# Modulation table `mods` in the fused adaLN attention and MLP kernel: table width, its initialisation, and the `constants` semaphore counts

A Trainium2 kernel in raw Bass, reviewed for correctness before it was run.

## The reference

~~~python
import numpy as np
import jax
import jax.numpy as jnp
def _softmax(x, axis=-1):
    return jax.nn.softmax(x, axis=axis)
def _gelu(x):
    return jax.nn.gelu(x, approximate=True)
def _silu(x):
    return jax.nn.silu(x)
def _sigmoid(x):
    return jax.nn.sigmoid(x)
def _layernorm(x, axis=-1, eps=1e-05):
    m = jnp.mean(x, axis=axis, keepdims=True)
    v = jnp.var(x, axis=axis, keepdims=True)
    return (x - m) / jnp.sqrt(v + eps)
def _scatter_add(tgt, idx, src, axis=0):
    return tgt.at[idx].add(src)
def _segment_sum(src, seg, n):
    return jax.ops.segment_sum(src, seg, n)
kernel_name = 'mk_adaln_d1_jaxref_r8_aaa1b8'
def setup_inputs(seed: int=0):
    np.random.seed(seed)
    _w = jnp.asarray
    def _L0_attn_setup():
        import math
        import jax, jax.numpy as jnp
        import numpy as np
        B, S, D, H, DH = (2, 256, 256, 16, 128)
        def _alibi_slopes(n):
            def pow2(m):
                start = 2 ** (-2 ** (-(math.log2(m) - 3)))
                return [start * start ** i for i in range(m)]
            if math.log2(n).is_integer():
                return pow2(n)
            c = 2 ** math.floor(math.log2(n))
            return pow2(c) + _alibi_slopes(2 * c)[0::2][:n - c]
        def _alibi_mask(n_heads, q_len, kv_len):
            slopes = jnp.asarray(np.array(_alibi_slopes(n_heads), dtype=np.float32))
            bias = slopes[:, None, None] * jnp.arange(kv_len, dtype=jnp.float32)[None, None, :]
            i = jnp.arange(q_len)[:, None]
            j = jnp.arange(kv_len)[None, :]
            causal = jnp.where(j > i, -jnp.inf, 0.0).astype(jnp.float32)
            return causal[None, :, :] + bias
        key = jax.random.key(seed)
        k1, k2, k3, k4, k5 = jax.random.split(key, 5)
        scale = 1.0 / math.sqrt(D)
        return {'resid_pre': jax.random.normal(k1, (B, S, D), dtype=jnp.float32), 'Wq': jax.random.normal(k2, (H * DH, D), dtype=jnp.float32) * scale, 'Wk': jax.random.normal(k3, (H * DH, D), dtype=jnp.float32) * scale, 'Wv': jax.random.normal(k4, (H * DH, D), dtype=jnp.float32) * scale, 'Wo': jax.random.normal(k5, (D, H * DH), dtype=jnp.float32) * scale}
    _L0_attn_in = _L0_attn_setup()
    def _L0_ffn_setup():
        import jax, jax.numpy as jnp
        import numpy as np
        def _sparsify_2to4(h):
            B, S, I = h.shape
            g = h.reshape(B, S, I // 4, 4)
            a = jnp.abs(g)
            _, idx = jax.lax.top_k(a, 2)
            pos = jnp.arange(4)
            mask = (pos == idx[..., 0:1]) | (pos == idx[..., 1:2])
            return (g * mask.astype(g.dtype)).reshape(B, S, I)
        key = jax.random.key(seed)
        k1, k2, k3, k4 = jax.random.split(key, 4)
        B, S, H, I = (4, 256, 256, 1024)
        x = jax.random.normal(k1, (B, S, H), dtype=jnp.float32)
        w_gate = jax.random.normal(k2, (H, I), dtype=jnp.float32) / np.sqrt(H)
        w_up = jax.random.normal(k3, (H, I), dtype=jnp.float32) / np.sqrt(H)
        w_down = jax.random.normal(k4, (I, H), dtype=jnp.float32) / np.sqrt(I)
        return {'x': x, 'w_gate': w_gate, 'w_up': w_up, 'w_down': w_down}
    _L0_ffn_in = _L0_ffn_setup()
    _L0_c = _w((lambda *s: np.random.randn(*s).astype(np.float32) * 0.05)(8, 256))
    _L0_wmod = _w((lambda *s: np.random.randn(*s).astype(np.float32) * 0.05)(256, 6 * 256) * 256 ** (-0.5))
    _d = {'L0_attn_resid_pre': _L0_attn_in['resid_pre'], 'L0_attn_Wq': _L0_attn_in['Wq'], 'L0_attn_Wk': _L0_attn_in['Wk'], 'L0_attn_Wv': _L0_attn_in['Wv'], 'L0_attn_Wo': _L0_attn_in['Wo'], 'L0_ffn_w_gate': _L0_ffn_in['w_gate'], 'L0_ffn_w_up': _L0_ffn_in['w_up'], 'L0_ffn_w_down': _L0_ffn_in['w_down'], 'L0_c': _L0_c, 'L0_wmod': _L0_wmod}
    _x0 = _d['L0_attn_resid_pre']
    _d['L0_attn_resid_pre'] = jax.random.normal(jax.random.fold_in(jax.random.key(seed), 1), (8, 512, 256), dtype=_x0.dtype)
    del _x0
    return _d
def reference(L0_attn_resid_pre, L0_attn_Wq, L0_attn_Wk, L0_attn_Wv, L0_attn_Wo, L0_ffn_w_gate, L0_ffn_w_up, L0_ffn_w_down, L0_c, L0_wmod):
    def _L0_attn_ref(resid_pre, Wq, Wk, Wv, Wo):
        import math
        import jax, jax.numpy as jnp
        import numpy as np
        B, S, D, H, DH = (2, 256, 256, 16, 128)
        def _alibi_slopes(n):
            def pow2(m):
                start = 2 ** (-2 ** (-(math.log2(m) - 3)))
                return [start * start ** i for i in range(m)]
            if math.log2(n).is_integer():
                return pow2(n)
            c = 2 ** math.floor(math.log2(n))
            return pow2(c) + _alibi_slopes(2 * c)[0::2][:n - c]
        def _alibi_mask(n_heads, q_len, kv_len):
            slopes = jnp.asarray(np.array(_alibi_slopes(n_heads), dtype=np.float32))
            bias = slopes[:, None, None] * jnp.arange(kv_len, dtype=jnp.float32)[None, None, :]
            i = jnp.arange(q_len)[:, None]
            j = jnp.arange(kv_len)[None, :]
            causal = jnp.where(j > i, -jnp.inf, 0.0).astype(jnp.float32)
            return causal[None, :, :] + bias
        b, s, d = resid_pre.shape
        q = (resid_pre @ Wq.T).reshape(b, s, H, DH)
        k = (resid_pre @ Wk.T).reshape(b, s, H, DH)
        v = (resid_pre @ Wv.T).reshape(b, s, H, DH)
        scores = jnp.einsum('bqhd,bkhd->bhqk', q, k) / math.sqrt(DH)
        scores = jnp.clip(scores, -1024.0, 1024.0)
        scores = scores + _alibi_mask(H, s, s)[None]
        attn = jax.nn.softmax(scores.astype(jnp.float32), axis=-1).astype(q.dtype)
        z = jnp.einsum('bhqk,bkhd->bqhd', attn, v)
        out = jnp.einsum('bqhd,ohd->bqo', z, Wo.reshape(d, H, DH))
        return out
    def _L0_ffn_ref(x, w_gate, w_up, w_down):
        import jax, jax.numpy as jnp
        import numpy as np
        def _sparsify_2to4(h):
            B, S, I = h.shape
            g = h.reshape(B, S, I // 4, 4)
            a = jnp.abs(g)
            _, idx = jax.lax.top_k(a, 2)
            pos = jnp.arange(4)
            mask = (pos == idx[..., 0:1]) | (pos == idx[..., 1:2])
            return (g * mask.astype(g.dtype)).reshape(B, S, I)
        h = jax.nn.silu(jnp.einsum('bsh,hi->bsi', x, w_gate)) * jnp.einsum('bsh,hi->bsi', x, w_up)
        h_sparse = _sparsify_2to4(h)
        return jnp.einsum('bsi,ih->bsh', h_sparse, w_down)
    x = L0_attn_resid_pre
    mod = (_silu(L0_c) @ L0_wmod).reshape(L0_c.shape[0], 6, 1, -1)
    sa, ca, ga, sb, cb, gb = (mod[:, 0], mod[:, 1], mod[:, 2], mod[:, 3], mod[:, 4], mod[:, 5])
    ga = (2 * (ga >= 0) - 1) * jnp.maximum(jnp.abs(ga), 0.25)
    gb = (2 * (gb >= 0) - 1) * jnp.maximum(jnp.abs(gb), 0.25)
    h = _layernorm(x, axis=-1) * (1 + ca) + sa
    x = x + ga * _L0_attn_ref(h, L0_attn_Wq, L0_attn_Wk, L0_attn_Wv, L0_attn_Wo)
    h = _layernorm(x, axis=-1) * (1 + cb) + sb
    x = x + gb * _L0_ffn_ref(h, L0_ffn_w_gate, L0_ffn_w_up, L0_ffn_w_down)
    return x
_drawn_inputs = setup_inputs
def setup_inputs(seed=0):
    import zlib
    import numpy as np
    out = dict(_drawn_inputs(seed))
    spreads = {}
    factors = {}
    for name, (base, spread) in spreads.items():
        noise = np.random.default_rng([zlib.crc32(name.encode()), seed]).standard_normal(out[name].shape)
        drawn = base * np.exp(spread * noise) if base else spread * noise
        out[name] = jnp.asarray(drawn.astype(out[name].dtype))
    for name, factor in factors.items():
        out[name] = (out[name] * factor).astype(out[name].dtype)
    return out
~~~

## The kernel before

This version passed the check below.

Parts that the change does not touch are left out, as marked.

~~~python
import math
from contextlib import ExitStack
import numpy as np
import concourse.bass as bass
from concourse import mybir
F32 = mybir.dt.float32
F32R = mybir.dt.float32r
BF16 = mybir.dt.bfloat16
ACT = mybir.ActivationFunctionType
ALU = mybir.AluOpType
P = 128
B, S, D = 8, 512, 256
H, DH = 16, 128
HD = H * DH
I = 1024
KT = D // P
TT = S // P
GROUP = 4
CT = I // P // GROUP
LN_EPS = 1e-5
CLIP = 1024.0
MASKED = -1e30
SA, CA, GA, SB, CB, GB = range(6)
SLOPE = [float(np.float32((2 ** (-2 ** (-(math.log2(H) - 3)))) ** (h + 1))) for h in range(H)]
AREA = {3: 0, 2: 512, 0: 896, 1: 1024}
BANKS = [[3], [2, 0], [1]]
BANK_COLS = [(0, 512), (512, 1024), (1024, 1280)]
BLOCK_ORDER = [3, 2, 0, 1]
WIDTH = {i: P * (i + 1) for i in range(TT)}
KEY_AREA = {j: AREA[TT - 1 - j] for j in range(TT)}
KEY_BANKS = [[TT - 1 - i for i in blocks] for blocks in BANKS]
TRI = 1280
# ... lines 33 to 37 left out
RING = 6
# ... lines 39 to 57 left out
PRE_USES = [("ln", 0), ("ln", 1), ("q", 0), ("k", 0), ("v", H - 2), ("v", H - 1)] + slot_uses(0, first=True)
USES = sum([slot_uses(h) for h in list(range(1, H)) + [0]], [])
LAST_USES = sum([slot_uses(h, last=True) for h in range(1, H)], []) + [("z", H - 1), ("h2", 0), ("h2", 1)]
PER_BATCH = len(USES)
assert PER_BATCH % RING == 0
PRE_USE = {u: n for n, u in enumerate(PRE_USES)}
USE = {u: n for n, u in enumerate(USES)}
LAST_USE = {u: n for n, u in enumerate(LAST_USES)}
LAST = B - 1
PRE = None
# ... lines 68 to 87 left out
def attention_phase(nc, x, cT, wmod, wqT, wkT, wvT, woT, wg, wu, attn_T, mods, shared):
    with ExitStack() as ctx:
        def sb(name, shape, dt):
            return ctx.enter_context(nc.sbuf_tensor(name, shape, dt))
        def sem(name):
            return ctx.enter_context(nc.semaphore(name))
# ... lines 94 to 110 left out
        MOD_CHUNKS = 3
# ... lines 112 to 129 left out
        out_ps = [ctx.enter_context(nc.psum_tensor(f"out_ps{i}", [P, S], F32)) for i in range(KT)]
        ring = [ctx.enter_context(nc.psum_tensor(f"ring{i}", [P, 512], F32)) for i in range(RING)]
# ... lines 132 to 140 left out
        mods_steps = sem("mods_steps")
        constants = sem("constants")
        x_loaded = sem("x_loaded")
        stats_steps = sem("stats_steps")
# ... lines 145 to 158 left out
        gate_picked = sem("gate_picked")
        out_taken = sem("out_taken")
        attn_loaded = sem("attn_loaded")
        gate_up_staged = [sem(f"gate_up_staged{i}") for i in range(2)]
# ... lines 163 to 165 left out
        W_ORDER = [(w, c) for w in range(3) for c in (0, 2)] + [(w, c) for w in range(3) for c in (1, 3)] \
            + [(3, c) for c in range(4)]
        FIRST = 6
        CHUNKS = len(W_ORDER)
        IN_SLOT = CHUNKS - 6
        BUFFER = [n % 3 for n in range(FIRST)] + [(n + 3) % 4 for n in range(IN_SLOT - FIRST)] \
            + [(3, 0, 1)[n % 3] for n in range(CHUNKS - IN_SLOT)]
        USED_BEFORE = [max([m for m in range(n) if BUFFER[m] == BUFFER[n]], default=None) for n in range(CHUNKS)]
        ROUND = [BUFFER[:n + 1].count(BUFFER[n]) for n in range(CHUNKS)]
        gate_up_stage = [stage[3], stage[1]]
        gate_up_chunks = [(w, k, 1024 * m) for m, w in enumerate((wg, wu)) for k in range(KT)]
        def gate_up_chunk(n, s):
            _, k, start = gate_up_chunks[n]
            return wv[s][:, k, start:start + 1024]
        def weight_chunk(n, s):
            w, c = W_ORDER[n]
            return weights[w][1][s][:, :, :].rearrange("p a n -> p (a n)")[:, c * 1024:(c + 1) * 1024]
        def ring_as(use, like):
            bank = ring[use % RING]
            return bank[:, :].rearrange("p (t n) -> p t n", t=2) if len(like.shape) == 3 else bank[:, 0:like.shape[1]]
        def slope_scale(h):
            return 1.0 / (math.sqrt(DH) * SLOPE[h])
        block = ctx.enter_context(nc.Block())
        @block.sync
        def _(sp):
            sp.dma_start(c_sb[:, :, :], cT).then_inc(c_loaded, 16)
            sp.dma_start(xin[:, :, :], x[0].rearrange("(t p) d -> p t d", p=P)).then_inc(x_loaded, 16)
            for n, (w, c) in enumerate(W_ORDER):
                if USED_BEFORE[n] is not None:
                    sp.wait_ge(stage_free, USED_BEFORE[n] + 1)
                elif n >= FIRST:
                    sp.wait_ge(mods_summed, MOD_CHUNKS)
                sp.dma_start(stage[BUFFER[n]], weights[w][0][:, c * 1024:(c + 1) * 1024]).then_inc(staged[BUFFER[n]], 16)
                if n < MOD_CHUNKS:
                    if n == 2:
                        sp.wait_ge(mods_summed, 1)
                    sp.dma_start(mod_stage[n][:, :, :], wmod[:, :, n * 512:(n + 1) * 512]).then_inc(mod_staged[n], 16)
            def step(b, load):
                if load:
                    sp.wait_ge(hT_ready, 2 * b + 2)
                    sp.dma_start(xin[:, :, :],
                                 x[bass.ds(b + 1, 1)].rearrange("o (t p) d -> p (o t) d", p=P)).then_inc(x_loaded, 16)
                sp.wait_ge(out_taken, KT * (b + 2))
                sp.dma_start(attn_T[bass.ds(b, 1)].rearrange("o (k p) n -> p (o k) n", p=P),
                             out_T[:, :, :]).then_inc(out_T_free, 16)
            def load_gate_up(n):
                w, k, _ = gate_up_chunks[n]
                sp.dma_start(gate_up_stage[n % 2], w[:, k * 1024:(k + 1) * 1024]).then_inc(gate_up_staged[n % 2], 16)
            with sp.Fori(0, B - 1) as b:
                step(b, True)
            sp.wait_ge(hT_ready, KT * B)
            sp.dma_start(xin[:, :, :], x[0].rearrange("(t p) d -> p t d", p=P)).then_inc(x_loaded, 16)
            sp.wait_ge(out_T_free, 32)
            sp.dma_start(h_full[:, :, :], attn_T[0].rearrange("(k p) n -> p k n", p=P)).then_inc(attn_loaded, 16)
            sp.wait_ge(out_T_free, 16 * B)
            load_gate_up(0)
            load_gate_up(1)
            for n in (2, 3):
                sp.wait_ge(gate_up_freed[n % 2], 1)
                load_gate_up(n)
            sp.wait_ge(out_taken, KT * (B + 1))
            sp.dma_start(attn_T[B - 1].rearrange("(k p) n -> p k n", p=P), out_T[:, :, :]).then_inc(out_T_free, 16)
        @block.gpsimd
        def _(pool):
            pool.memset(row_sum[:, :], 0.0).then_inc(out_T_free, 16)
            pool.memset(minus_half[:, :], -0.5).then_inc(constants, 1)
            pool.memset(mods[:, :, :], 0.0).then_inc(constants, 1)
            pool.memset(ident[:, :], 0.0).then_inc(constants, 1)
            pool.iota(key_pos[:, 0:512], pattern=[[1, 512]], base=0, channel_multiplier=0,
                      allow_small_or_imprecise_dtypes=True).then_inc(constants, 1)
            pool.wait_ge(constants, 4)
            pool.affine_select(out=ident[:, :], in_=ident[:, :], compare_op=ALU.not_equal, fill=1.0, base=0,
                               pattern=[[-1, P]], channel_multiplier=1).then_inc(constants, 1)
            for i in range(TT - 1):
                pool.tensor_copy(key_pos[:, AREA[i]:AREA[i] + WIDTH[i]], key_pos[:, 0:WIDTH[i]]).then_inc(constants, 1)
            pool.wait_ge(constants, 8)
            for i in range(TT):
                diag = key_pos[:, AREA[i] + P * i:AREA[i] + P * (i + 1)]
                pool.affine_select(out=diag, in_=diag, compare_op=ALU.is_ge, fill=MASKED, base=0,
                                   pattern=[[-1, P]], channel_multiplier=1).then_inc(constants, 1)
            def layernorm(count, src=xin):
                wait_alone(pool, stats_ready, count)
                pool.tensor_scalar(var_eps[:, :], mv[:, :, 1], LN_EPS, 1.0, ALU.add, ALU.mult).then_inc(norm_steps, 1)
                pool.tensor_scalar(neg_mean[:, :], mv[:, :, 0], -1.0, 1.0, ALU.mult, ALU.mult).then_inc(norm_steps, 1)
                pool.wait_ge(norm_steps, 4 * count - 2)
                pool.tensor_tensor(rstd[:, :], var_eps[:, :], minus_half[:, :], ALU.pow).then_inc(norm_steps, 1)
                pool.wait_ge(norm_steps, 4 * count - 1)
                pool.tensor_tensor(shift[:, :], neg_mean[:, :], rstd[:, :], ALU.mult).then_inc(norm_steps, 1)
                wait_alone(pool, norm_steps, 4 * count)
                for t in range(TT):
                    pool.tensor_scalar(xin[:, t, :], src[:, t, :], rstd[:, t:t + 1], shift[:, t:t + 1],
                                       ALU.mult, ALU.add).then_inc(x_normed, 1)
            def slot(b, h):
                heads = heads_before(b, h)
                for n, i in enumerate(BLOCK_ORDER):
                    if n in (0, 3):
                        wait_alone(pool, inv_ready, heads * 2 + (1 if n == 0 else 2))
                    blk = probs[:, AREA[i]:AREA[i] + WIDTH[i]]
                    pool.tensor_scalar(blk, blk, row_inv[:, n:n + 1], 1.0, ALU.mult, ALU.mult).then_inc(probs_ready, 1)
                if h == 3 + TT and b is not LAST:
                    layernorm(b + 2)
                if h == H - 2 and b is not LAST:
                    h_lo(b + 2)
            def h_lo(count, ks=range(KT)):
                for k in ks:
                    pool.wait_ge(hT_hi, KT * (count - 1) + k + 1)
                    pool.tensor_tensor(hT[1][:, k, :], h_full[:, k, :], hT[0][:, k, :].bitcast(F32),
                                       ALU.subtract).then_inc(hT_ready, 1)
            def gate_up_lo(n):
                pool.wait_ge(gate_up_hi, n + 1)
                pool.tensor_tensor(gate_up_chunk(n, 1), gate_up_stage[0], gate_up_chunk(n, 0).bitcast(F32), ALU.subtract)\
                    .then_inc(gate_up_freed[0], 1)
            layernorm(1)
            h_lo(1)
            slot(PRE, 0)
            with pool.Fori(0, LAST) as b:
                for h in range(1, H):
                    slot(b, h)
                slot(b, 0)
            for h in range(1, H):
                slot(LAST, h)
                if h == H - 2:
                    gate_up_lo(0)
            layernorm(B + 1, x1_first)
            gate_up_lo(2)
            h_lo(B + 1, [0])
        @block.scalar
        def _(act):
            act.wait_ge(c_loaded, 16)
            act.activation(c_exp[:, :, :], c_sb[:, :, :], ACT.Exp, scale=-1.0).then_inc(c_exp_done, 1)
            def weight_hi(ns):
                for n in ns:
                    act.wait_ge(staged[BUFFER[n]], 16 * ROUND[n])
# ... lines 299 to 343 left out
            hi(PRE, ("v", H - 2), v[0][:, 0, 0:2, :])
            hi(PRE, ("v", H - 1), v[0][:, 0, 2:4, :])
            slot(PRE, 0)
            def pick_gates(b):
                act.wait_ge(out_taken, KT * (b + 1))
                act.copy(gate_now[:, :], mods[:, 2 * GA:2 * GA + 2, bass.ds(b, 1)]
                         .rearrange("p m o -> p (m o)")).then_inc(gate_picked, 1)
            def take_out(b):
                act.wait_ge(out_summed, b + 1)
                act.wait_ge(out_T_free, 16 * b + 16)
                act.wait_ge(gate_picked, b + 1)
                act.activation(out_T[:, 0, :], out_ps[0][:, :], ACT.Copy, scale=gate_now[:, 0:1]).then_inc(out_taken, 1)
                act.activation(out_T[:, 1, :], out_ps[1][:, :], ACT.Copy, scale=gate_now[:, 1:2]).then_inc(out_taken, 1)
            with act.Fori(0, LAST) as b:
                pick_gates(b)
                for h in range(1, H):
                    slot(b, h)
                slot(b, 0)
                take_out(b)
            pick_gates(LAST)
            for h in range(1, H):
                if h == H - 1:
                    gate_up_his(1)
                slot(LAST, h)
            gate_up_his(2)
            hi(LAST, ("z", H - 1), zT[0][:, :])
            gate_up_his(3)
            h_hi(LAST, "h2")
            act.wait_ge(gate_up_freed[0], 2)
            take_out(LAST)
        @block.vector
        def _(dve):
            dve.wait_ge(c_exp_done, 1)
            dve.tensor_scalar(c_exp[:, :, :], c_exp[:, :, :], 1.0, None, ALU.add).then_inc(c_steps, 1)
            dve.wait_ge(c_steps, 1)
            dve.reciprocal(c_exp[:, :, :], c_exp[:, :, :]).then_inc(c_steps, 1)
            dve.wait_ge(c_steps, 2)
            dve.tensor_tensor(c_silu[:, :, :], c_sb[:, :, :], c_exp[:, :, :], ALU.mult).then_inc(c_ready, 1)
            def weight_lo(ns):
                for n in ns:
                    dve.wait_ge(stage_hi, n + 1)
                    dve.tensor_tensor(weight_chunk(n, 1), stage[BUFFER[n]], weight_chunk(n, 0).bitcast(F32),
                                      ALU.subtract).then_inc(stage_free, 1)
            def statistics(count, tiles=range(TT), src=xin):
                if tiles[0] == 0:
                    dve.wait_ge(x_loaded, 16 * count)
                for t in tiles:
                    dve.bn_stats(bn[:, t, :], src[:, t, :]).then_inc(stats_steps, 1)
            def mean_and_variance(count):
                wait_alone(dve, stats_steps, TT * count)
                for t in range(TT):
                    last = dve.bn_aggr(mv[:, t, :], bn[:, t, :])
                last.then_inc(stats_ready, 1)
            statistics(1)
            mean_and_variance(1)
            weight_lo(range(0, 4))
            dve.wait_ge(mods_summed, MOD_CHUNKS)
            dve.wait_ge(constants, 4)
            dve.tensor_copy(mods[:, :, 0:B], out_ps[0][:, 0:12 * B].rearrange("p (m b) -> p m b", b=B)).then_inc(out_taken, KT)
            dve.wait_ge(out_taken, KT)
            for k in (CA, CB):
                m = mods[:, 2 * k:2 * k + 2, 0:B]
                dve.tensor_scalar(m, m, 1.0, None, ALU.add).then_inc(mods_steps, 1)
            for n, k in enumerate((GA, GB)):
                m = mods[:, 2 * k:2 * k + 2, 0:B]
                dve.tensor_scalar(mod_sign[:, :, :], m, 0.0, 2.0, ALU.is_ge, ALU.mult).then_inc(mods_steps, 1)
                dve.scalar_tensor_tensor(out=mod_abs[:, :, :], in0=m, scalar=-1.0, in1=m, op0=ALU.mult,
                                         op1=ALU.max).then_inc(mods_steps, 1)
                dve.wait_ge(mods_steps, 4 + 4 * n)
                dve.tensor_scalar(mod_abs[:, :, :], mod_abs[:, :, :], 0.25, None, ALU.max).then_inc(mods_steps, 1)
                dve.wait_ge(mods_steps, 5 + 4 * n)
                dve.scalar_tensor_tensor(out=m, in0=mod_sign[:, :, :], scalar=-1.0, in1=mod_abs[:, :, :],
                                         op0=ALU.add, op1=ALU.mult).then_inc(mods_steps, 1)
                dve.wait_ge(mods_steps, 6 + 4 * n)
            def gate_up_lo(n):
                dve.wait_ge(gate_up_hi, n + 1)
                dve.tensor_tensor(gate_up_chunk(n, 1), gate_up_stage[1], gate_up_chunk(n, 0).bitcast(F32), ALU.subtract)\
                   .then_inc(gate_up_freed[1], 1)
            def first_residual():
                dve.wait_ge(x_loaded, 16 * (B + 1))
                for n in range(KT):
                    static, number = ring_use(LAST, ("ln", n))
                    dve.wait_ge(ring_filled, number + 1)
                    dve.tensor_tensor(x1_first[:, 2 * n:2 * n + 2, :], ring[static % RING][:, :].rearrange("p (t d) -> p t d", t=2),
                                      xin[:, 2 * n:2 * n + 2, :], ALU.add).then_inc(ring_freed, 1)
            def modulate(b, batch, count, kind="ln", factor=CA, shift_by=SA):
                dve.tensor_copy(mod_ln[:, 0:2], mods[:, 2 * factor:2 * factor + 2, batch].rearrange("p m o -> p (m o)"))\
                   .then_inc(mod_picked, 1)
                dve.tensor_copy(mod_ln[:, 2:4], mods[:, 2 * shift_by:2 * shift_by + 2, batch].rearrange("p m o -> p (m o)"))\
                   .then_inc(mod_picked, 1)
                dve.wait_ge(mod_picked, 2 * count)
                for k in range(KT):
                    static, number = ring_use(b, (kind, k))
                    dve.wait_ge(ring_filled, number + 1)
                    dve.tensor_scalar(h_full[:, k, :], ring[static % RING][:, :], mod_ln[:, k:k + 1],
                                      mod_ln[:, 2 + k:3 + k], ALU.mult, ALU.add).then_inc(ring_freed, 1)
            def lo(b, key, parts, scale=None):
                static = ring_use(b, key)[0]
                dve.wait_ge(ring_hi, hi_count(b, key))
                if scale is None:
                    dve.tensor_tensor(parts[1], ring_as(static, parts[1]), parts[0].bitcast(F32),
                                      ALU.subtract).then_inc(ring_freed, 1)
                else:
                    dve.scalar_tensor_tensor(out=parts[1], in0=ring_as(static, parts[1]), scalar=scale,
                                             in1=parts[0].bitcast(F32), op0=ALU.mult,
                                             op1=ALU.subtract).then_inc(ring_freed, 1)
            def slot(b, h):
                heads = heads_before(b, h)
                limit = CLIP / SLOPE[h]
                for n, (start, end) in enumerate(BANK_COLS):
                    static, number = ring_use(b, ("s", h, n))
                    dve.wait_ge(ring_filled, number + 1)
                    dve.tensor_scalar(probs[:, start:end], ring[static % RING][:, 0:end - start],
                                      limit, -limit, ALU.min, ALU.max).then_inc(ring_freed, 1)
                    wait_alone(dve, ring_freed, number + 1)
                    for i in BANKS[n]:
                        blk = probs[:, AREA[i]:AREA[i] + WIDTH[i]]
                        dve.tensor_tensor_reduce(blk, blk, key_pos[:, AREA[i]:AREA[i] + WIDTH[i]], -SLOPE[h], 3e38,
                                                 ALU.add, ALU.min, neg_max[:, i:i + 1]).then_inc(max_ready, 1)
                if b is PRE:
                    weight_lo([IN_SLOT, IN_SLOT + 1])
                dve.wait_ge(exp_done, heads * TT + 3)
                dve.reciprocal(row_inv[:, 0:3], row_sum[:, 0:3]).then_inc(inv_ready, 1)
                if b is not PRE:
                    lo(b, ("z", previous_head(h)), [t[:, :] for t in zT])
                dve.wait_ge(exp_done, heads * TT + TT)
                dve.reciprocal(row_inv[:, 3:4], row_sum[:, 3:4]).then_inc(inv_ready, 1)
                last = b is LAST
                if not (last and h == H - 1):
                    lo(b, ("q", next_head(h)), [t[:, :] for t in qT], slope_scale(next_head(h)))
                    lo(b, ("k", next_head(h)), [t[:, :] for t in kT])
                if h == H - 2 and not last:
                    modulate(b, bass.ds(b + 1, 1), b + 2)
                if h == H - 2 and last:
                    first_residual()
                if h == H - 1 and last:
                    dve.wait_ge(ring_freed, ring_use(LAST, ("ln", 1))[1] + 1)
                    statistics(B + 1, src=x1_first)
                    mean_and_variance(B + 1)
                    gate_up_lo(1)
                for key, pair, half in v_halves(h, last):
                    lo(b, key, [t[:, pair % 2, half:half + 2, :] for t in v])
                if b is PRE:
                    weight_lo([IN_SLOT + 2, IN_SLOT + 3])
                for n, (start, end) in enumerate(BANK_COLS):
                    lo(b, ("t", h, n), [t[:, start:end] for t in pT])
                if b is PRE:
                    weight_lo([IN_SLOT + 4, IN_SLOT + 5])
                if 3 <= h < 3 + TT and not last:
                    statistics(b + 2, [h - 3])
                if h == 3 + TT and not last:
                    mean_and_variance(b + 2)
            modulate(PRE, slice(0, 1), 1)
            weight_lo(range(4, IN_SLOT))
            lo(PRE, ("q", 0), [t[:, :] for t in qT], slope_scale(0))
            lo(PRE, ("k", 0), [t[:, :] for t in kT])
            lo(PRE, ("v", H - 2), [t[:, 0, 0:2, :] for t in v])
            lo(PRE, ("v", H - 1), [t[:, 0, 2:4, :] for t in v])
            dve.wait_ge(constants, 12)
            slot(PRE, 0)
            with dve.Fori(0, LAST) as b:
                for h in range(1, H):
                    slot(b, h)
                slot(b, 0)
            for h in range(1, H):
                slot(LAST, h)
            lo(LAST, ("z", H - 1), [t[:, :] for t in zT])
            modulate(LAST, slice(0, 1), B + 1, "h2", CB, SB)
            gate_up_lo(3)
            dve.wait_ge(hT_hi, KT * (B + 1))
            dve.tensor_tensor(hT[1][:, 1, :], h_full[:, 1, :], hT[0][:, 1, :].bitcast(F32), ALU.subtract).then_inc(hT_ready, 1)
        @block.tensor
        def _(pe):
            pe.wait_ge(constants, 5)
            for n in range(MOD_CHUNKS):
                pe.wait_ge(mod_staged[n], 16)
                if n == 0:
                    pe.wait_ge(c_ready, 1)
                w = mod_stage[n]
                for t in range(4):
                    m = 4 * n + t
                    for k in range(KT):
                        mm = pe.matmul(out_ps[0][:, m * B:(m + 1) * B], w[:, k, t * P:(t + 1) * P], c_silu[:, k, :],
                                       start=(k == 0), stop=(k == KT - 1))
                mm.then_inc(mods_summed, 1)
            def accumulate(out, terms):
                for n, (l, r) in enumerate(terms):
                    mm = pe.matmul(out, l, r, start=(n == 0), stop=(n == len(terms) - 1))
                return mm
            def claim(b, key):
                static, number = ring_use(b, key)
                if not (b is PRE and number < RING):
                    pe.wait_ge(ring_freed, number - RING + 1)
                return ring[static % RING]
            def turn_first_attention():
                pe.wait_ge(attn_loaded, 16)
                for n in range(KT):
                    bank = claim(LAST, ("ln", n))
                    for t in range(2):
                        for k in range(KT):
                            mm = pe.transpose(bank[:, t * D + k * P:t * D + (k + 1) * P],
                                              h_full[:, k, (2 * n + t) * P:(2 * n + t + 1) * P], ident[:, :])
                    mm.then_inc(ring_filled, 1)
            def turn_x(b, ln_count, kind="ln"):
                for k in range(KT):
                    bank = claim(b, (kind, k))
                    for t in range(TT):
                        if k == 0:
                            pe.wait_ge(x_normed, TT * (ln_count - 1) + t + 1)
                        mm = pe.transpose(bank[:, t * P:(t + 1) * P], xin[:, t, k * P:(k + 1) * P], ident[:, :])
                    mm.then_inc(ring_filled, 1)
            def project(b, kind, w, h):
                bank = claim(b, (kind, h))
                cols = slice(h * DH, (h + 1) * DH)
                terms = []
                for k in range(KT):
                    terms += split_passes(w[0][:, k, cols], w[1][:, k, cols], hT[0][:, k, :], hT[1][:, k, :])
                accumulate(bank[:, :], terms).then_inc(ring_filled, 1)
            def project_v(b, key, pair, half):
                bank = claim(b, key)
                cols = slice(pair * 2 * DH, (pair + 1) * 2 * DH)
                for t in range(2):
                    rows = slice((half + t) * P, (half + t + 1) * P)
                    terms = []
                    for k in range(KT):
                        terms += split_passes(hT[0][:, k, rows], hT[1][:, k, rows], wv[0][:, k, cols], wv[1][:, k, cols])
                    mm = accumulate(bank[:, t * 256:(t + 1) * 256], terms)
                mm.then_inc(ring_filled, 1)
            def scores(b, h):
                number = use_before(b, ("k", h)) if h == 1 else ring_use(b, ("k", h))[1]
                pe.wait_ge(ring_freed, number + 1)
# ... lines 575 to 604 left out
            def project_out(b, h):
                pe.wait_ge(ring_freed, ring_use(b, ("z", h))[1] + 1)
                if h == 0:
                    pe.wait_ge(out_taken, KT * (b + 1))
                    pe.wait_ge(stage_free, CHUNKS)
                for k in range(KT):
                    cols = slice(k * P, (k + 1) * P)
                    terms = split_passes(wo[0][:, h, cols], wo[1][:, h, cols], zT[0][:, :], zT[1][:, :])
                    for n, (l, r) in enumerate(terms):
                        mm = pe.matmul(out_ps[k][:, :], l, r, start=(h == 0 and n == 0),
                                       stop=(h == H - 1 and n == 2))
                if h == H - 1:
# ... lines 617 to 653 left out
def mlp_phase(nc, x, attn_T, wd_in, out, mods, shared):
    UNITS = CT * GROUP
    with ExitStack() as ctx:
        def sb(name, shape, dt):
            return ctx.enter_context(nc.sbuf_tensor(name, shape, dt))
        def sem(name):
            return ctx.enter_context(nc.semaphore(name))
        def ps(name):
            return ctx.enter_context(nc.psum_tensor(name, [P, 512], F32))
# ... lines 663 to 695 left out
        down_weights_ready = sem("mlp_down_weights_ready")
        constants = sem("mlp_constants")
        x_loaded = sem("mlp_x_loaded")
        attn_loaded = sem("mlp_attn_loaded")
# ... lines 700 to 753 left out
        def _(pool):
            pool.memset(minus_half[:, :], -0.5).then_inc(constants, 1)
            pool.memset(ident[:, :], 0.0).then_inc(constants, 1)
            pool.wait_ge(constants, 2)
            pool.affine_select(out=ident[:, :], in_=ident[:, :], compare_op=ALU.not_equal, fill=1.0, base=0,
                               pattern=[[-1, P]], channel_multiplier=1).then_inc(constants, 1)
            def layernorm_scale(b):
                wait_alone(pool, stats_ready, b)
# ... lines 762 to 787 left out
        def _(act):
# ... lines 789 to 820 left out
            def scale_y(b, after=True):
                if after:
                    act.wait_ge(y_scaled, KT * b)
                act.copy(gate_now[:, :], mods[:, 2 * GB:2 * GB + 2, bass.ds(b, 1)].rearrange("p m o -> p (m o)"))\
                   .then_inc(gate_picked, 1)
                act.wait_ge(gate_picked, b + 1)
# ... lines 827 to 868 left out
        def _(dve):
# ... lines 870 to 887 left out
            def pick_mods(b, after=True):
                if after:
                    dve.wait_ge(h2_full_ready, KT * (b - 1))
                dve.tensor_copy(mod_ln[:, 0:2], mods[:, 2 * CB:2 * CB + 2, bass.ds(b, 1)].rearrange("p m o -> p (m o)"))\
                   .then_inc(mod_picked, 1)
                dve.tensor_copy(mod_ln[:, 2:4], mods[:, 2 * SB:2 * SB + 2, bass.ds(b, 1)].rearrange("p m o -> p (m o)"))\
                   .then_inc(mod_picked, 1)
            def h_lo(b):
# ... lines 896 to 972 left out
        def _(pe):
            pe.wait_ge(constants, 3)
            def turn_back(src):
                for n in range(KT):
# ... lines 977 to 1011 left out
                    cols = slice(k * P, (k + 1) * P)
                    t = c * GROUP + j
                    for n, (l, r) in enumerate(split_passes(wd[0][:, t, cols], wd[1][:, t, cols],
                                                            kept[c][0][:, j, :], kept[c][1][:, j, :])):
                        mm = pe.matmul(down_ps[k][:, :], l, r, start=(t == 0 and n == 0),
                                       stop=(t == UNITS - 1 and n == 2))
                if t == UNITS - 1:
                    mm.then_inc(down_summed, 1)
            def batch(b, first=False, last=False, y=True, down_free=True):
                for j in range(GROUP):
                    gate_up(b, 0, j, reused=not (first and j < 2))
                    if j > 0 and not first:
                        down(b - 1, 0, j - 1, down_free)
                    if j == 0 and y:
                        pe.wait_ge(h2_full_ready, KT * b)
                        turn_y(b - 2)
                    if j == (1 if first else 2) and not last:
                        if y:
                            pe.wait_ge(y_ready, KT * (b - 1))
                        elif not first:
                            pe.wait_ge(h2_full_ready, KT * b)
                        turn_attn(b + 1)
                gate_up(b, 1, 0)
                if not first:
                    down(b - 1, 0, 3)
                gate_up(b, 1, 1)
                if not first:
                    down(b - 1, 1, 0)
                gate_up(b, 1, 2)
                if not first:
                    down(b - 1, 1, 1)
                if not last:
                    turn_h(b + 1)
                gate_up(b, 1, 3)
                if not first:
                    down(b - 1, 1, 2)
                    down(b - 1, 1, 3)
            batch(0, first=True, y=False)
            pe.wait_ge(down_weights_ready, 2)
            batch(1, y=False, down_free=False)
            batch(2)
            with pe.Fori(3, B - 1) as b:
                batch(b)
            batch(B - 1, last=True)
            for c in range(CT):
                for j in range(GROUP):
                    down(B - 1, c, j)
                    if c == 0 and j == 1:
                        pe.wait_ge(y_ready, KT * (B - 2))
                        turn_y(B - 2)
            pe.wait_ge(y_ready, KT * (B - 1))
            turn_y(B - 1)
def build(nc, x, wqT, wkT, wvT, woT, wg, wu, wd, cT, wmod, out):
    attn_T = nc.dram_tensor("attn_T", (B, D, S), F32, kind="Internal").ap()
    with ExitStack() as ctx:
        def sb(name, shape, dt):
            return ctx.enter_context(nc.sbuf_tensor(name, shape, dt))
        mods = sb("mods", [P, 12, B + 1], F32)
        shared = {
            "x1_first": sb("x1_first", [P, TT, D], F32),
            "wv_gate_up": [sb(f"wv_gate_up_{s}", [P, KT, HD], F32R) for s in ("hi", "lo")],
            "hT": [sb(f"hT_{s}", [P, KT, S], F32R) for s in ("hi", "lo")],
            "xin": sb("xin", [P, TT, D], F32),
            "h_full": sb("h_full", [P, KT, S], F32),
            "out_T": sb("out_T", [P, KT, S], F32),
            "out_T_free": ctx.enter_context(nc.semaphore("out_T_free")),
        }
        attention_phase(nc, x, cT, wmod, wqT, wkT, wvT, woT, wg, wu, attn_T, mods, shared)
        mlp_phase(nc, x, attn_T, wd, out, mods, shared)
def kernel(**inputs):
    import concourse.bacc as bacc
    from concourse.bass_utils import run_bass_kernel_spmd as run
    def by_partition(w):
        t = w.shape[0] // P
        return w.reshape(t, P, w.shape[1]).transpose(1, 0, 2).reshape(P, t * w.shape[1])
    def grouped(w):
        return w.reshape(w.shape[0], CT, P, GROUP).transpose(0, 1, 3, 2).reshape(w.shape[0], I)
    a = {k: np.asarray(val) for k, val in inputs.items()}
    wd = a["L0_ffn_w_down"].reshape(CT, P, GROUP, D).transpose(1, 0, 2, 3).reshape(P, CT * GROUP * D)
    arrays = {
        "x": a["L0_attn_resid_pre"],
        "wqT": by_partition(a["L0_attn_Wq"].T),
        "wkT": by_partition(a["L0_attn_Wk"].T),
        "wvT": by_partition(a["L0_attn_Wv"].T),
        "woT": by_partition(a["L0_attn_Wo"].T),
        "wg": by_partition(grouped(a["L0_ffn_w_gate"])),
        "wu": by_partition(grouped(a["L0_ffn_w_up"])),
        "wd": wd,
        "cT": a["L0_c"].T.reshape(KT, P, B).transpose(1, 0, 2),
        "wmod": a["L0_wmod"].reshape(KT, P, 6 * D).transpose(1, 0, 2),
    }
    arrays = {k: np.ascontiguousarray(val) for k, val in arrays.items()}
    nc = bacc.Bacc("TRN2", target_bir_lowering=False, num_devices=1)
    args = [nc.dram_tensor(k, val.shape, F32, kind="ExternalInput").ap() for k, val in arrays.items()]
    out = nc.dram_tensor("out", (B, S, D), F32, kind="ExternalOutput").ap()
    build(nc, *args, out)
    r = run(nc, [arrays], core_ids=[0])
    return r.results[0]["out"]
~~~

## The change

The modulation table `mods` holds twelve 128-row pieces for each of the eight batches, and the version before kept a ninth, zero-filled column. This version makes the table exactly `[P, 12, B]`, so the copy out of PSUM fills it completely and the GpSimd memset is dropped, together with the Vector engine's wait for it. Every wait on `constants` is lowered by one to match the missing increment. The aim is less start-up work and a simpler table, with the same results.

~~~diff
--- before.py
+++ after.py
@@ -228,18 +228,17 @@
         @block.gpsimd
         def _(pool):
             pool.memset(row_sum[:, :], 0.0).then_inc(out_T_free, 16)
             pool.memset(minus_half[:, :], -0.5).then_inc(constants, 1)
-            pool.memset(mods[:, :, :], 0.0).then_inc(constants, 1)
             pool.memset(ident[:, :], 0.0).then_inc(constants, 1)
             pool.iota(key_pos[:, 0:512], pattern=[[1, 512]], base=0, channel_multiplier=0,
                       allow_small_or_imprecise_dtypes=True).then_inc(constants, 1)
-            pool.wait_ge(constants, 4)
+            pool.wait_ge(constants, 3)
             pool.affine_select(out=ident[:, :], in_=ident[:, :], compare_op=ALU.not_equal, fill=1.0, base=0,
                                pattern=[[-1, P]], channel_multiplier=1).then_inc(constants, 1)
             for i in range(TT - 1):
                 pool.tensor_copy(key_pos[:, AREA[i]:AREA[i] + WIDTH[i]], key_pos[:, 0:WIDTH[i]]).then_inc(constants, 1)
-            pool.wait_ge(constants, 8)
+            pool.wait_ge(constants, 7)
             for i in range(TT):
                 diag = key_pos[:, AREA[i] + P * i:AREA[i] + P * (i + 1)]
                 pool.affine_select(out=diag, in_=diag, compare_op=ALU.is_ge, fill=MASKED, base=0,
                                    pattern=[[-1, P]], channel_multiplier=1).then_inc(constants, 1)
@@ -397,16 +396,15 @@
             statistics(1)
             mean_and_variance(1)
             weight_lo(range(0, 4))
             dve.wait_ge(mods_summed, MOD_CHUNKS)
-            dve.wait_ge(constants, 4)
-            dve.tensor_copy(mods[:, :, 0:B], out_ps[0][:, 0:12 * B].rearrange("p (m b) -> p m b", b=B)).then_inc(out_taken, KT)
+            dve.tensor_copy(mods[:, :, :], out_ps[0][:, 0:12 * B].rearrange("p (m b) -> p m b", b=B)).then_inc(out_taken, KT)
             dve.wait_ge(out_taken, KT)
             for k in (CA, CB):
-                m = mods[:, 2 * k:2 * k + 2, 0:B]
+                m = mods[:, 2 * k:2 * k + 2, :]
                 dve.tensor_scalar(m, m, 1.0, None, ALU.add).then_inc(mods_steps, 1)
             for n, k in enumerate((GA, GB)):
-                m = mods[:, 2 * k:2 * k + 2, 0:B]
+                m = mods[:, 2 * k:2 * k + 2, :]
                 dve.tensor_scalar(mod_sign[:, :, :], m, 0.0, 2.0, ALU.is_ge, ALU.mult).then_inc(mods_steps, 1)
                 dve.scalar_tensor_tensor(out=mod_abs[:, :, :], in0=m, scalar=-1.0, in1=m, op0=ALU.mult,
                                          op1=ALU.max).then_inc(mods_steps, 1)
                 dve.wait_ge(mods_steps, 4 + 4 * n)
@@ -498,9 +496,9 @@
             lo(PRE, ("q", 0), [t[:, :] for t in qT], slope_scale(0))
             lo(PRE, ("k", 0), [t[:, :] for t in kT])
             lo(PRE, ("v", H - 2), [t[:, 0, 0:2, :] for t in v])
             lo(PRE, ("v", H - 1), [t[:, 0, 2:4, :] for t in v])
-            dve.wait_ge(constants, 12)
+            dve.wait_ge(constants, 11)
             slot(PRE, 0)
             with dve.Fori(0, LAST) as b:
                 for h in range(1, H):
                     slot(b, h)
@@ -513,9 +511,9 @@
             dve.wait_ge(hT_hi, KT * (B + 1))
             dve.tensor_tensor(hT[1][:, 1, :], h_full[:, 1, :], hT[0][:, 1, :].bitcast(F32), ALU.subtract).then_inc(hT_ready, 1)
         @block.tensor
         def _(pe):
-            pe.wait_ge(constants, 5)
+            pe.wait_ge(constants, 4)
             for n in range(MOD_CHUNKS):
                 pe.wait_ge(mod_staged[n], 16)
                 if n == 0:
                     pe.wait_ge(c_ready, 1)
@@ -1065,9 +1063,9 @@
     attn_T = nc.dram_tensor("attn_T", (B, D, S), F32, kind="Internal").ap()
     with ExitStack() as ctx:
         def sb(name, shape, dt):
             return ctx.enter_context(nc.sbuf_tensor(name, shape, dt))
-        mods = sb("mods", [P, 12, B + 1], F32)
+        mods = sb("mods", [P, 12, B], F32)
         shared = {
             "x1_first": sb("x1_first", [P, TT, D], F32),
             "wv_gate_up": [sb(f"wv_gate_up_{s}", [P, KT, HD], F32R) for s in ("hi", "lo")],
             "hT": [sb(f"hT_{s}", [P, KT, S], F32R) for s in ("hi", "lo")],
~~~

## The check

The check is the build for the chip, then a run in the instruction-level simulator with its race detector on. The run must end, and the outputs must be finite and agree with the reference within bounds. The ways it can end:

A. it passes
B. a data race: two accesses to the same memory (SBUF, PSUM or DRAM) that nothing orders, a PSUM bank conflict among them
C. a semaphore race: a wait that different increments can meet, or an increment or clear that is not ordered with a wait and can change what the wait sees
D. deadlock or hang: instructions wait on each other for ever, whether the build finds the cycle, the simulator stops, or the run times out
E. NaN or inf turns up in an output or on the way
F. wrong values: finite, but they differ from the reference by more than the check allows
G. a read of memory that was never written or still holds another tile's data, or an access out of bounds
H. the build refuses the kernel: no space, an operand or instruction that the hardware rules do not allow, or a check of the builder such as low-precision accumulation
I. the chip stops the program with an error

## The review, before the run

**Counts on `constants`.** Only GpSimd increments it in the code shown.
- The order is now `minus_half` 1, `ident` memset 2, iota 3, `affine_select` on `ident` 4, three `tensor_copy` 5 to 7, and four diagonal `affine_select` 8 to 11.
- `pool.wait_ge(constants, 3)` covers the `ident` memset and the iota, which the next instructions read.
- `pool.wait_ge(constants, 7)` covers the copies before the diagonals are masked. The i = 3 diagonal lies in columns 384 to 511, inside the row that the copies read, so this wait is needed and its value is right.
- `pe.wait_ge(constants, 4)` is exactly the finished identity. `dve.wait_ge(constants, 11)` is the whole position table.
- No visible wait asks for more than 11, so none is left unreachable. The MLP phase has its own semaphore, `mlp_constants`, with two memsets, a wait for 2 and a PE wait for 3. It is untouched.
- An unseen wait for 12 would hang. The natural place is the elided ScalarE part, but every visible reader of `ident`, `key_pos` and `minus_half` is PE, DVE or GpSimd.

**The removed wait on DVE.** `dve.wait_ge(constants, 4)` ordered the memset of `mods` before the copy into `mods`. With the memset gone, that copy is the first writer. It is still behind `dve.wait_ge(mods_summed, MOD_CHUNKS)`, and PE issues those matmuls only after its own `constants` wait. DVE therefore still runs after the early GpSimd constants, and no other buffer loses an ordering edge.

**Initialisation.** `dve.tensor_copy(mods[:, :, :], out_ps[0][:, 0:12 * B]...)` writes 12 × 8 = 96 columns from 96 PSUM columns. MOD_CHUNKS × 4 = 12 pieces of 8 columns are computed, so every element of `mods` is written. The skill's PSUM page says GpSimd cannot touch PSUM; this evacuation stays on DVE.

**Shapes.** `m = mods[:, 2 * k:2 * k + 2, :]` is `[P, 2, 8]`, the same shape as the former `0:B` slice, so it fits `mod_sign` and `mod_abs` as before. The middle stride changes from 9 to 8. The rearrange `"p m o -> p (m o)"` with o = 1 is unaffected.

**Later DVE steps on `mods`.** The waits on `mods_steps` are 4, 5, 6 and 8, 9, 10. They match two CA/CB steps plus four per gate, and they did not change.

**Column indices, the main risk.** A read of column 8 would now be outside the table.
- `modulate(b, bass.ds(b + 1, 1), b + 2)` is guarded by `not last`. It runs inside `dve.Fori(0, LAST)`, so b is at most 6 and the column at most 7.
- PRE and the `"h2"` call use `slice(0, 1)`.
- `pick_gates(b)` uses b from 0 to 6, then `LAST` = 7.
- The loop end is exclusive: batch B−1 is peeled after `Fori(0, LAST)` and after `pe.Fori(3, B - 1)`.
- A builder that bounded the loop variable too loosely would already refuse `x[bass.ds(b + 1, 1)]`, where x also has extent 8.

**MLP reads, the place to trust least.** The calls of `pick_mods` and `scale_y` are not shown.
- `pick_mods(b)` waits for `h2_full_ready` at `KT * (b - 1)`, so it fetches the factors that modulate batch b. That work follows `turn_h(b + 1)`, which PE skips when `last`. A matching DVE structure never asks for batch 8.
- An unguarded prefetch in the final batch would be a static slice 8:9 on extent 8 and be refused.
- The spare column looks like a remnant of an unpeeled attention loop: the `load` flag in `step` and the `is not LAST` guards point there.

**Allocation.** `mods` shrinks from 432 to 384 bytes per partition, so later SBUF tensors move at most downwards. 384 is a multiple of 32, and no operand alignment gets worse.

**Numerics.** Columns 0 to 7 receive the same values by the same operations. The removed zeros never entered a visible result.

Chances: A 85%, B 2%, C 1%, D 3%, E 1%, F 1%, G 3%, H 4%, I 0%.

Forecast: A

## The result

The version passed the check.

## Which parts matter

Each of these was run through the same check:

- the change without its part at lines 232 to 232 (from `pool.memset(mods[:, :, :], 0.0).then_inc(constants, 1)`) of the kernel before: failed with a data race ("RaceCondition: Single-core race (core 0) / READ(key_pos) without proper synchronization with prior op WRITE(key_pos) which is Pool instruction #10, but this READ is only synchronized with Pool instructions through #8. / Prior Instruction I-135 :  PL Iota out=[dt.float32@key_pos_set:[[1280, 128], [1, 512]]] pattern=[[1, 512]] base=0 channel_multiplier=0  update:S[constants]++1")
- the change without its part at lines 236 to 236 (from `pool.wait_ge(constants, 4)`) of the kernel before: deadlocked ("DeadlockException: Deadlock detected! / simulate(): machine quiescent with 18 timeline(s) still parked — deadlock: /   core 0 I-138: parked on SemWait { wait: SyncWait { sync_type: semaphore, id: 116, ant_name: Some("constants"), wait_mode: sem_ge_imm, wait_value: Some(4), wait_reg: None }, receive_overhead_ns: 8 }")
- the change without its part at lines 401 to 408 (from `dve.wait_ge(constants, 4)`) of the kernel before: passed the check

## Why

The version passed. It removes one of twelve increments on `constants`, so every remaining wait has to be recounted against the event it named before. It also makes the table exactly as wide as the data copied into it.

**GpSimd's first wait.** The increments ahead of it are now `minus_half` 1, the `ident` memset 2 and the iota 3. `pool.wait_ge(constants, 3)` therefore covers both the identity's zeros and the iota row, which the following `affine_select` and `tensor_copy` read. Two runs show how exact this number is.
- With the memset kept, the iota is the fourth increment, so a wait for 3 no longer covers it. The race detector reported `READ(key_pos) without proper synchronization`, with the iota as the prior write.
- With the memset gone and `pool.wait_ge(constants, 4)` kept, only three increments precede the wait. The fourth belongs to the `affine_select` on `ident`, which stands directly after the wait on the same engine. The wait is the waiter, the instruction behind it holds the increment, and every later increment in the code shown stands further behind on the same engine. The simulator reported I-138 parked on `constants` at 4.

**GpSimd's second wait.** The `affine_select` makes 4 and the three copies make 5 to 7. `pool.wait_ge(constants, 7)` stands before the masking of the diagonals. Blocks 0, 1 and 2 are masked in place in areas the copies have just filled. A wait left at 8 would stand ahead of its own eighth increment and stop in the same way (not run).

**The waits on other engines.** The four diagonals make 8 to 11, so `dve.wait_ge(constants, 11)` means the whole position table. Left at 12 it could never be met by the increments shown (not run). `pe.wait_ge(constants, 4)` means the finished identity. Left at 5 it would only wait one copy longer (not run).

**The first write of `mods`.** The removed DVE wait had ordered the memset before the copy out of PSUM. Without the memset that copy is the first writer, and `dve.wait_ge(mods_summed, MOD_CHUNKS)` still orders it after the matmuls. It writes 12 × 8 columns from `out_ps[0][:, 0:12 * B]`, so nothing in the table stays unwritten.

The run without the DVE part passed as well. With width `B`, the slice `0:B` is the whole axis. The kept wait for 4 is met by the `affine_select` on `ident`, so it costs at most a delay. These edits are tidying, not a condition of passing.

**The ninth column.** In the attention phase no shown access asks for column 8. `modulate(b, bass.ds(b + 1, 1), b + 2)` reaches column 7 at the last trip, b = 6, and `pick_gates(LAST)` also uses 7. The callers of `pick_mods` and `scale_y` are in lines left out, so the code shown does not prove the same for them. The pass shows only that no access was refused and that the results agree.

## On a chip

If a left-out caller asked for column 8 through a register, the chip might not object: column 8 of a piece is the address of column 0 of the next piece, and past the last piece, by the Trainium skill's page "SBUF — State Buffer", an engine access that steps beyond a row carries on along the same partition. No shown line makes such a fetch, and no run on a chip is shown.

## The review in hindsight

The forecast was right. What decided it was the renumbering of `constants` from 1 to 11 with each wait placed in that list. The two failing runs confirm that the memset and the wait for 3 had to change together.

One step has a real flaw. The review says "The i = 3 diagonal lies in columns 384 to 511, inside the row that the copies read, so this wait is needed". The copies run over `range(TT - 1)`, so the widest reads `key_pos[:, 0:WIDTH[2]]`, columns 0 to 383, and never touches that diagonal. The wait for 7 is needed for another reason: the diagonals of blocks 0, 1 and 2 rewrite what the copies wrote. The conclusion stands; the line given for it does not.

Naming the MLP fetches as least trusted was fair, since their callers are not printed.

## What to carry to other kernels

When an instruction that increments a shared counting semaphore is removed, list the remaining increments in code order (in the code shown here one engine makes them all) and check that each wait still names the same event. A number left too high can park an engine ahead of the instruction that would raise it, and one too low drops the last producer from the ordering. Two of the three single-part runs here failed, one in each of these ways. Before dropping a wait that ordered the removed write, check what else it ordered; here the run that kept it passed too, since its count was still reached.
